# Tensor-engine issue order in the fused mLSTM and LoRA loop (`turn_cd`), and a new PSUM home for the transposed gate product

A Trainium2 kernel in raw Bass, reviewed for correctness before it was run.

## The reference

~~~python
import numpy as np
import jax
import jax.numpy as jnp
def _softmax(x, axis=-1):
    return jax.nn.softmax(x, axis=axis)
def _gelu(x):
    return jax.nn.gelu(x, approximate=True)
def _silu(x):
    return jax.nn.silu(x)
def _sigmoid(x):
    return jax.nn.sigmoid(x)
def _layernorm(x, axis=-1, eps=1e-05):
    m = jnp.mean(x, axis=axis, keepdims=True)
    v = jnp.var(x, axis=axis, keepdims=True)
    return (x - m) / jnp.sqrt(v + eps)
def _scatter_add(tgt, idx, src, axis=0):
    return tgt.at[idx].add(src)
def _segment_sum(src, seg, n):
    return jax.ops.segment_sum(src, seg, n)
kernel_name = 'mk_xattn_ffn_d2_seqx_r4_d2b562'
def setup_inputs(seed: int=0):
    np.random.seed(seed)
    _w = jnp.asarray
    def _rec_inputs():
        import jax
        import jax.numpy as jnp
        _rk = jax.random.key(seed)
        x = -0.0002928 + 1 * jax.random.normal(jax.random.fold_in(_rk, 1), (16, 128, 256), jnp.float32)
        _lenS = 128 - jax.random.randint(jax.random.fold_in(_rk, 7), (16,), 0, max(1, 128 // 4) + 1, jnp.int32)
        _lenS2 = 128 - jax.random.randint(jax.random.fold_in(_rk, 8), (16,), 0, max(1, 128 // 4) + 1, jnp.int32)
        _ctx_1024P = jax.random.normal(jax.random.fold_in(_rk, 11), (16, 16, 256), jnp.float32)
        _ctx_1024c = jax.random.dirichlet(jax.random.fold_in(_rk, 511), 0.3 * jnp.ones((16,), jnp.float32), (16, 128))
        _ctx_1024t = jnp.einsum('bsk,bkd->bsd', _ctx_1024c, _ctx_1024P)
        _ctx_1024t = _ctx_1024t * jax.lax.rsqrt(jnp.mean(jnp.square(_ctx_1024t)) + 1e-12) * 0.953939
        ctx_1024 = -1.39393e-06 + 0.999914 * (_ctx_1024t + 0.3 * jax.random.normal(jax.random.fold_in(_rk, 611), (16, 128, 256), jnp.float32))
        return (x, ctx_1024)
    x, ctx_1024 = _rec_inputs()
    def _L0_xattn_setup():
        import jax, jax.numpy as jnp
        import numpy as np
        NUM_HEADS = 16
        def _split_heads(x, h):
            B, S, D = x.shape
            return x.reshape(B, S, h, D // h).transpose(0, 2, 1, 3)
        key = jax.random.key(seed)
        ks = jax.random.split(key, 7)
        B, S, D = (2, 512, 256)
        scale = 1.0 / np.sqrt(D)
        return {'queries': jax.random.normal(ks[0], (B, S, D), jnp.float32), 'keys': jax.random.normal(ks[1], (B, S, D), jnp.float32), 'values': jax.random.normal(ks[2], (B, S, D), jnp.float32), 'Wq': jax.random.normal(ks[3], (D, D), jnp.float32) * scale, 'Wk': jax.random.normal(ks[4], (D, D), jnp.float32) * scale, 'Wv': jax.random.normal(ks[5], (D, D), jnp.float32) * scale, 'Wo': jax.random.normal(ks[6], (D, D), jnp.float32) * scale}
    _L0_xattn_all = _L0_xattn_setup()
    _L0_xattn_in = {k: v for k, v in _L0_xattn_all.items() if k in ('Wq', 'Wk', 'Wv', 'Wo')}
    del _L0_xattn_all
    def _L0_ffn_setup():
        import jax, jax.numpy as jnp
        import numpy as np
        LN_EPS = 1e-05
        def layernorm(x, g, b):
            mu = jnp.mean(x, axis=-1, keepdims=True)
            var = jnp.mean((x - mu) ** 2, axis=-1, keepdims=True)
            return (x - mu) * jax.lax.rsqrt(var + LN_EPS) * g + b
        def act_quant_fake(x):
            scale = 127.0 / jnp.clip(jnp.max(jnp.abs(x), axis=-1, keepdims=True), 1e-05)
            return jnp.clip(jnp.round(x * scale), -128.0, 127.0) / scale
        def weight_quant_fake(w):
            scale = 1.0 / jnp.clip(jnp.mean(jnp.abs(w)), 1e-05)
            return jnp.clip(jnp.round(w * scale), -1.0, 1.0) / scale
        def bitlinear(x, w, b):
            dqx = act_quant_fake(x)
            dqw = weight_quant_fake(w)
            return jnp.einsum('btd,hd->bth', dqx, dqw) + b
        key = jax.random.key(seed)
        ks = jax.random.split(key, 5)
        B, T, D, H = (8, 1024, 256, 1024)
        return {'x': jax.random.normal(ks[0], (B, T, D), dtype=jnp.float32), 'ln1_g': jnp.ones((D,), jnp.float32), 'ln1_b': jnp.zeros((D,), jnp.float32), 'w1': jax.random.normal(ks[1], (H, D), dtype=jnp.float32) * (1.0 / np.sqrt(D)), 'b1': jax.random.normal(ks[2], (H,), dtype=jnp.float32) * 0.02, 'ln2_g': jnp.ones((H,), jnp.float32), 'ln2_b': jnp.zeros((H,), jnp.float32), 'w2': jax.random.normal(ks[3], (D, H), dtype=jnp.float32) * (1.0 / np.sqrt(H)), 'b2': jax.random.normal(ks[4], (D,), jnp.float32) * 0.02}
    _L0_ffn_all = _L0_ffn_setup()
    _L0_ffn_in = {k: v for k, v in _L0_ffn_all.items() if k in ('ln1_g', 'ln1_b', 'w1', 'b1', 'ln2_g', 'ln2_b', 'w2', 'b2')}
    del _L0_ffn_all
    def _L1_xattn_setup():
        import jax, jax.numpy as jnp
        import numpy as np
        B, S, DIM, NH = (2, 512, 256, 8)
        DH = DIM // NH
        GATE_SOFT_CAP = 15.0
        BACKEND_EPS = 5e-05
        NORM_EPS = 1e-06
        def _mlstm_parallel(q, k, v, i_pre, f_pre):
            log_fg = jax.nn.log_sigmoid(f_pre)
            lf_cs = jnp.cumsum(log_fg, axis=-1)
            lf = jnp.concatenate([jnp.zeros_like(lf_cs[..., :1]), lf_cs], axis=-1)
            log_d = lf[..., 1:, None] - lf[..., None, 1:] + i_pre[..., None, :]
            t_idx = jnp.arange(q.shape[2])
            mask = t_idx[:, None] >= t_idx[None, :]
            log_d = jnp.where(mask, log_d, -jnp.inf)
            m = jnp.max(log_d, axis=-1, keepdims=True)
            d_mat = jnp.exp(log_d - m)
            scores = jnp.einsum('bhtd,bhsd->bhts', q, k) * (1.0 / np.sqrt(DH))
            s_mat = scores * d_mat
            denom = jnp.maximum(jnp.abs(jnp.sum(s_mat, axis=-1, keepdims=True)), jnp.exp(-m)) + BACKEND_EPS
            return jnp.einsum('bhts,bhsd->bhtd', s_mat, v) / denom
        key = jax.random.key(seed)
        kq, kk, kv, kw = jax.random.split(key, 4)
        q = jax.random.normal(kq, (B, S, DIM), dtype=jnp.float32)
        k = jax.random.normal(kk, (B, S, DIM), dtype=jnp.float32)
        v = jax.random.normal(kv, (B, S, DIM), dtype=jnp.float32)
        ifgate_w = 0.02 * jax.random.normal(kw, (2 * NH, 3 * DIM), dtype=jnp.float32)
        ifgate_b = jnp.concatenate([jnp.full((NH,), -10.0, dtype=jnp.float32), jnp.linspace(3.0, 6.0, NH, dtype=jnp.float32)])
        outnorm_w = jnp.zeros((DIM,), dtype=jnp.float32)
        return {'q': q, 'k': k, 'v': v, 'ifgate_w': ifgate_w, 'ifgate_b': ifgate_b, 'outnorm_w': outnorm_w}
    _L1_xattn_all = _L1_xattn_setup()
    _L1_xattn_in = {k: v for k, v in _L1_xattn_all.items() if k in ('ifgate_w', 'ifgate_b', 'outnorm_w')}
    del _L1_xattn_all
    def _L1_ffn_setup():
        import jax, jax.numpy as jnp
        import numpy as np
        key = jax.random.key(seed)
        ks = jax.random.split(key, 5)
        B, S, D_in, D_out, E, R = (4, 256, 256, 256, 8, 16)
        x = jax.random.normal(ks[0], (B, S, D_in), dtype=jnp.float32)
        weight = jax.random.normal(ks[1], (D_out, D_in), dtype=jnp.float32) / np.sqrt(D_in)
        gate_w = jax.random.normal(ks[2], (E, D_in), dtype=jnp.float32) / np.sqrt(D_in)
        lora_U = jax.random.normal(ks[3], (E, R, D_in), dtype=jnp.float32) / np.sqrt(D_in)
        lora_V = jax.random.normal(ks[4], (E, D_out, R), dtype=jnp.float32) / np.sqrt(R)
        return {'x': x, 'weight': weight, 'gate_w': gate_w, 'lora_U': lora_U, 'lora_V': lora_V}
    _L1_ffn_all = _L1_ffn_setup()
    _L1_ffn_in = {k: v for k, v in _L1_ffn_all.items() if k in ('weight', 'gate_w', 'lora_U', 'lora_V')}
    del _L1_ffn_all
    return {'x': x, 'ctx_1024': ctx_1024, 'L0_xattn_Wq': _L0_xattn_in['Wq'], 'L0_xattn_Wk': _L0_xattn_in['Wk'], 'L0_xattn_Wv': _L0_xattn_in['Wv'], 'L0_xattn_Wo': _L0_xattn_in['Wo'], 'L0_ffn_ln1_g': _L0_ffn_in['ln1_g'], 'L0_ffn_ln1_b': _L0_ffn_in['ln1_b'], 'L0_ffn_w1': _L0_ffn_in['w1'], 'L0_ffn_b1': _L0_ffn_in['b1'], 'L0_ffn_ln2_g': _L0_ffn_in['ln2_g'], 'L0_ffn_ln2_b': _L0_ffn_in['ln2_b'], 'L0_ffn_w2': _L0_ffn_in['w2'], 'L0_ffn_b2': _L0_ffn_in['b2'], 'L1_xattn_ifgate_w': _L1_xattn_in['ifgate_w'], 'L1_xattn_ifgate_b': _L1_xattn_in['ifgate_b'], 'L1_xattn_outnorm_w': _L1_xattn_in['outnorm_w'], 'L1_ffn_weight': _L1_ffn_in['weight'], 'L1_ffn_gate_w': _L1_ffn_in['gate_w'], 'L1_ffn_lora_U': _L1_ffn_in['lora_U'], 'L1_ffn_lora_V': _L1_ffn_in['lora_V']}
def reference(x, ctx_1024, L0_xattn_Wq, L0_xattn_Wk, L0_xattn_Wv, L0_xattn_Wo, L0_ffn_ln1_g, L0_ffn_ln1_b, L0_ffn_w1, L0_ffn_b1, L0_ffn_ln2_g, L0_ffn_ln2_b, L0_ffn_w2, L0_ffn_b2, L1_xattn_ifgate_w, L1_xattn_ifgate_b, L1_xattn_outnorm_w, L1_ffn_weight, L1_ffn_gate_w, L1_ffn_lora_U, L1_ffn_lora_V):
    import jax
    import jax.numpy as jnp
    def _L0_xattn_ref(queries, keys, values, Wq, Wk, Wv, Wo):
        import jax, jax.numpy as jnp
        import numpy as np
        NUM_HEADS = 16
        def _split_heads(x, h):
            B, S, D = x.shape
            return x.reshape(B, S, h, D // h).transpose(0, 2, 1, 3)
        h = NUM_HEADS
        q = _split_heads(queries @ Wq, h)
        k = _split_heads(keys @ Wk, h)
        v = _split_heads(values @ Wv, h)
        dh = q.shape[-1]
        scores = jnp.einsum('bhqd,bhkd->bhqk', q, k) / jnp.sqrt(jnp.float32(dh))
        attn = jax.nn.softmax(scores, axis=-1)
        y = jnp.einsum('bhqk,bhkd->bhqd', attn, v)
        B, _, S, _ = y.shape
        y = y.transpose(0, 2, 1, 3).reshape(B, S, h * dh)
        return y @ Wo
    def _L0_ffn_ref(x, ln1_g, ln1_b, w1, b1, ln2_g, ln2_b, w2, b2):
        import jax, jax.numpy as jnp
        import numpy as np
        LN_EPS = 1e-05
        def layernorm(x, g, b):
            mu = jnp.mean(x, axis=-1, keepdims=True)
            var = jnp.mean((x - mu) ** 2, axis=-1, keepdims=True)
            return (x - mu) * jax.lax.rsqrt(var + LN_EPS) * g + b
        def act_quant_fake(x):
            scale = 127.0 / jnp.clip(jnp.max(jnp.abs(x), axis=-1, keepdims=True), 1e-05)
            return jnp.clip(jnp.round(x * scale), -128.0, 127.0) / scale
        def weight_quant_fake(w):
            scale = 1.0 / jnp.clip(jnp.mean(jnp.abs(w)), 1e-05)
            return jnp.clip(jnp.round(w * scale), -1.0, 1.0) / scale
        def bitlinear(x, w, b):
            dqx = act_quant_fake(x)
            dqw = weight_quant_fake(w)
            return jnp.einsum('btd,hd->bth', dqx, dqw) + b
        h = layernorm(x, ln1_g, ln1_b)
        h = bitlinear(h, w1, b1)
        h = jax.nn.gelu(h, approximate=False)
        h = layernorm(h, ln2_g, ln2_b)
        h = bitlinear(h, w2, b2)
        return h
    def _L1_xattn_ref(q, k, v, ifgate_w, ifgate_b, outnorm_w):
        import jax, jax.numpy as jnp
        import numpy as np
        B, S, DIM, NH = (2, 512, 256, 8)
        DH = DIM // NH
        GATE_SOFT_CAP = 15.0
        BACKEND_EPS = 5e-05
        NORM_EPS = 1e-06
        def _mlstm_parallel(q, k, v, i_pre, f_pre):
            log_fg = jax.nn.log_sigmoid(f_pre)
            lf_cs = jnp.cumsum(log_fg, axis=-1)
            lf = jnp.concatenate([jnp.zeros_like(lf_cs[..., :1]), lf_cs], axis=-1)
            log_d = lf[..., 1:, None] - lf[..., None, 1:] + i_pre[..., None, :]
            t_idx = jnp.arange(q.shape[2])
            mask = t_idx[:, None] >= t_idx[None, :]
            log_d = jnp.where(mask, log_d, -jnp.inf)
            m = jnp.max(log_d, axis=-1, keepdims=True)
            d_mat = jnp.exp(log_d - m)
            scores = jnp.einsum('bhtd,bhsd->bhts', q, k) * (1.0 / np.sqrt(DH))
            s_mat = scores * d_mat
            denom = jnp.maximum(jnp.abs(jnp.sum(s_mat, axis=-1, keepdims=True)), jnp.exp(-m)) + BACKEND_EPS
            return jnp.einsum('bhts,bhsd->bhtd', s_mat, v) / denom
        b, s, dim = q.shape
        gate_in = jnp.concatenate([q, k, v], axis=-1)
        pre = gate_in @ ifgate_w.T + ifgate_b
        pre = GATE_SOFT_CAP * jnp.tanh(pre / GATE_SOFT_CAP)
        i_pre = pre[..., :NH].transpose(0, 2, 1)
        f_pre = pre[..., NH:].transpose(0, 2, 1)
        qh = q.reshape(b, s, NH, DH).transpose(0, 2, 1, 3)
        kh = k.reshape(b, s, NH, DH).transpose(0, 2, 1, 3)
        vh = v.reshape(b, s, NH, DH).transpose(0, 2, 1, 3)
        h = _mlstm_parallel(qh, kh, vh, i_pre, f_pre)
        rrms = jax.lax.rsqrt(jnp.mean(h * h, axis=-1, keepdims=True) + NORM_EPS)
        gain = (1.0 + outnorm_w).reshape(1, NH, 1, DH)
        h = h * rrms * gain
        return h.transpose(0, 2, 1, 3).reshape(b, s, dim)
    def _L1_ffn_ref(x, weight, gate_w, lora_U, lora_V):
        import jax, jax.numpy as jnp
        import numpy as np
        scaling = 1.0 / lora_U.shape[1]
        B, S, D_in = x.shape
        xt = x.reshape(-1, D_in)
        gate = jax.nn.softmax(xt @ gate_w.T, axis=-1)
        base = xt @ weight.T
        t = jnp.einsum('nh,erh->ner', xt, lora_U)
        lora = jnp.einsum('ne,eor,ner->no', gate, lora_V, t)
        out = base + scaling * lora
        return out.reshape(B, S, -1)
    x = x + _L0_xattn_ref(_layernorm(x, axis=-1), ctx_1024, ctx_1024, L0_xattn_Wq, L0_xattn_Wk, L0_xattn_Wv, L0_xattn_Wo)
    x = x + _L0_ffn_ref(_layernorm(x, axis=-1), L0_ffn_ln1_g, L0_ffn_ln1_b, L0_ffn_w1, L0_ffn_b1, L0_ffn_ln2_g, L0_ffn_ln2_b, L0_ffn_w2, L0_ffn_b2)
    x = x + _L1_xattn_ref(_layernorm(x, axis=-1), ctx_1024, ctx_1024, L1_xattn_ifgate_w, L1_xattn_ifgate_b, L1_xattn_outnorm_w)
    x = x + _L1_ffn_ref(_layernorm(x, axis=-1), L1_ffn_weight, L1_ffn_gate_w, L1_ffn_lora_U, L1_ffn_lora_V)
    return x
_drawn_inputs = setup_inputs
def setup_inputs(seed=0):
    import zlib
    import numpy as np
    out = dict(_drawn_inputs(seed))
    spreads = {'L0_ffn_ln1_g': (1.0, 0.2),
     'L0_ffn_ln1_b': (0.0, 0.1),
     'L0_ffn_ln2_g': (1.0, 0.2),
     'L0_ffn_ln2_b': (0.0, 0.1),
     'L1_xattn_outnorm_w': (0.0, 0.1)}
    factors = {'L0_ffn_b1': 2.799,
     'L0_ffn_b2': 3.796,
     'L1_ffn_gate_w': 5.731,
     'L1_ffn_lora_U': 3.982,
     'L1_ffn_lora_V': 3.971}
    for name, (base, spread) in spreads.items():
        noise = np.random.default_rng([zlib.crc32(name.encode()), seed]).standard_normal(out[name].shape)
        drawn = base * np.exp(spread * noise) if base else spread * noise
        out[name] = jnp.asarray(drawn.astype(out[name].dtype))
    for name, factor in factors.items():
        out[name] = (out[name] * factor).astype(out[name].dtype)
    return out
~~~

## The kernel before

This version passed the check below.

Parts that the change does not touch are left out, as marked.

~~~python
from contextlib import ExitStack
import concourse.bass as bass
from concourse import mybir
F32 = mybir.dt.float32
BF16 = mybir.dt.bfloat16
ALU = mybir.AluOpType
ACT = mybir.ActivationFunctionType
AX_X = mybir.AxisListType.X
NB, S, D = 16, 128, 256
KC = D // 128
H0, DH0 = 16, 16
H1, DH1 = 8, 32
F = 1024
FC = F // 128
E, R = 8, 16
ER = E * R
NM = D + ER + E
EPS = 1e-5
MAGIC = 12582912.0
PARTS = 3
STACK = 6 * DH0
LOADED = 7 * 16
STORED = 2 * 16
GP = 2
NG = NB // GP
# ... lines 26 to 28 left out
def peeled(t, n, unroll, stages):
    return [Turn(b, b % unroll, b // unroll) if 0 <= b < n else None for b in range(t, t - stages, -1)]
def pipeline(eng, n, unroll, stages, turn, head=4, first=0, tail=True):
    for t in range(first, n + stages - 1 if tail else n):
        turn(*peeled(t, n, unroll, stages))
def done(eng, sem, at, count, per=1, extra=0):
# ... lines 35 to 50 left out
def build(nc, A):
    ctx = ExitStack()
    with ctx:
        def sb(name, shape, dt=F32):
            return ctx.enter_context(nc.sbuf_tensor(name, shape, dt))
        def sem(name):
            return ctx.enter_context(nc.semaphore(name))
        scr_q = nc.dram_tensor("scr_q", [NG, PARTS, GP, 128, KC * S], BF16, kind="Internal").ap()
        scr_k = nc.dram_tensor("scr_k", [NG, PARTS, GP, 128, KC * S], BF16, kind="Internal").ap()
        X = sb("X", [128, NB, D])
        CTXT = sb("CTXT", [128, KC, NB * S])
        QT = sb("QT", [128, KC, NB * S])
# ... lines 63 to 67 left out
        wg = sb("wg", [128, 2 * KC + KC, 2 * H1])
        wd = sb("wd", [128, KC, NM]); wlv = sb("wlv", [ER, D])
        rows = sb("rows", [128, 4 * D + 2 * H1 + 3 * F])
        ln1g, ln1b, b2r, gain = [rows[:, i * D:(i + 1) * D] for i in range(4)]
        ln2g, ln2b, b1r = [rows[:, 4 * D + i * F:4 * D + (i + 1) * F] for i in range(3)]
        gbias = rows[:, 4 * D + 3 * F:]
        identf = sb("identf", [128, 128]); identb = sb("identb", [128, 128], BF16)
        upper = sb("upper", [128, 128]); maskb = sb("maskb", [128, 128], BF16)
        onesf = sb("onesf", [128, 128]); mhalf = sb("mhalf", [128, H1])
# ... lines 77 to 99 left out
        PS = ctx.enter_context(nc.psum_tensor("PS", [128, 8, 512], F32))
# ... lines 101 to 144 left out
        PRET = w1f[:].rearrange("p c n -> p (c n)")[0:2 * H1, :]
# ... lines 146 to 164 left out
        APARTS = sb("APARTS", [128, 4, S], BF16); MPARTS = sb("MPARTS", [128, 4, S], BF16)
# ... lines 166 to 172 left out
        smT = [lnb[i][:].rearrange("p c t -> p (c t)") for i in range(2)]
        yTc = sb("yTc", [128, 512]); yc = [sb(f"yc{i}", [128, H1, DH1 + 1]) for i in range(2)]; den = sb("den", [128, H1, 4])
        hd = [sb(f"hd{i}", [128, D]) for i in range(2)]
        hv = [hd[i][:].rearrange("p (h e) -> p h e", h=H1) for i in range(2)]
# ... lines 177 to 180 left out
        c_arg = sem("c_log_d_ready"); c_s = sem("c_scores_ready"); c_d = sem("c_d_ready")
        c_sm = sem("c_weights_ready"); c_pv = sem("c_pv_done"); c_yT = sem("c_yT_ready")
        c_t4 = sem("c_y_transposed"); c_ch = sem("c_norm_chain")
        c_ms = sem("c_meansq_ready"); c_sq = sem("c_squares_ready"); c_y = sem("c_y_ready"); c_yg = sem("c_gained_ready")
        c_rr = sem("c_rrms_ready"); c_x = sem("c_x_updated"); c_hd = sem("c_heads_ready")
# ... lines 186 to 188 left out
        esum = sb("esum", [128, 1])
        gt = sb("gt", [128, ER]); gtT = sb("gtT", [ER, S]); ngm = sb("ngm", [128, 1])
        outb = [rest[i][:, 0:D] for i in range(2)]
        d_c1 = sem("d_ln_chain"); d_w = sem("d_variance_ready"); d_r = sem("d_rstd_ready"); d_p = sem("d_power_ready")
        d_n = sem("d_ln_ready"); d_t = sem("d_ln_transposed"); d_xT = sem("d_xT_ready")
        d_m = sem("d_products_done"); d_mx = sem("d_gate_max_ready"); d_e = sem("d_gate_exp_ready")
        d_c2 = sem("d_gate_chain"); d_g = sem("d_gated_ready"); d_gt = sem("d_gated_transposed")
        d_gT = sem("d_gatedT_ready"); d_l = sem("d_lora_done"); d_o = sem("d_out_ready")
        d_st = [sem(f"d_stored{i}") for i in range(2)]
        block = ctx.enter_context(nc.Block())
        @block.sync
        def _(sp):
# ... lines 201 to 207 left out
            def load_weights(part):
# ... lines 209 to 212 left out
                elif part == 2:
                    sp.dma_start(w2f[:], chunks(A["w2T"])).then_inc(s_w12[1], 16)
                else:
                    sp.dma_start(wg[:], chunks(A["wg"])).then_inc(s_w, 16)
                    sp.dma_start(wd[:], chunks(A["wd"])).then_inc(s_w, 16)
                    sp.dma_start(wlv[:], A["loraV"]).then_inc(s_w, 16)
            def store_parts(g):
                sp.wait_ge(p_low, g + 1)
# ... lines 221 to 277 left out
        def _(pool):
# ... lines 279 to 284 left out
            step(gp.memset(mhalf[:], -0.5))
            step(gp.memset(identf[:], 0.0))
            step(gp.affine_select(out=identf[:], in_=identf[:], compare_op=ALU.not_equal, fill=1.0, base=0,
                                  pattern=[[-1, 128]], channel_multiplier=1))
            gp.memset(junk[:, 0:2], 0.0).then_inc(s_const, 1)
# ... lines 290 to 300 left out
            step(gp.memset(onesf[:], 1.0))
            step(gp.tensor_copy(identb[:], identf[:]))
            gp.memset(junk[:, 0:2], 0.0).then_inc(s_const, 1)
            pool.wait_ge(s_const, 2)
# ... lines 305 to 310 left out
            for k in range(PARTS):
                step(gp.tensor_copy(sel[:, k, :, k, :], identf[:].rearrange("p (b h) -> p b h", b=NB)))
            step(gp.memset(rowsel[:], 0.0))
            for k in range(4):
# ... lines 315 to 325 left out
            def ternary_step(step):
# ... lines 327 to 332 left out
                elif step % 3 == 1:
                    tlink(gp.tensor_scalar(w, w, MAGIC, -1.0, ALU.subtract, ALU.max))
                else:
                    gp.tensor_scalar(q, w, 1.0, None, ALU.min).then_inc(s_tern, 1)
            def scale_rows(i):
# ... lines 338 to 350 left out
            pool.wait_ge(s_rows, 16)
            pipeline(pool, NB, 4, 4, turn_a, tail=False)
            def turn_b(tau, _a, _b, p, q, _c, _d, e, _f, _g):
                if q:
# ... lines 355 to 393 left out
        def _(dve):
# ... lines 395 to 451 left out
            def sum_weights():
                dve.wait_ge(s_rows, 16)
                dve.wait_ge(s_w, 16 * 3)
                wlink(v.tensor_scalar(gain, gain, 1.0, None, ALU.add))
                wlink(v.tensor_scalar(wlv[:], wlv[:], 1.0 / R, None, ALU.mult))
                wlink(v.tensor_tensor(wg[:, KC:2 * KC, :], wg[:, KC:2 * KC, :], wg[:, 2 * KC:3 * KC, :], ALU.add))
            cl = Chain(dve, l_c, 7)
            def take_max(f, hg):
# ... lines 460 to 462 left out
                v.tensor_reduce(negm[f.slot % 2][:, 4 * hg:4 * hg + 4], PS[:, 2 + hg % 2, :].rearrange("p (h k) -> p h k", h=4),
                                AX_X, ALU.max, negate=True).then_inc(a_mx, 1)
            def normalise(c):
                y4 = PS[:, 6, :].rearrange("p (h e) -> p h e", h=H0)
# ... lines 467 to 493 left out
            def ln1_scale(d, centred):
# ... lines 495 to 503 left out
                dve.wait_ge(l_c, h1)
                top = cl.mark(v.tensor_reduce(z[:, 4:5], u1[d.b], AX_X, ALU.max, apply_absolute_value=True))
                dve.wait_ge(l_c, top)
                unit = cl.mark(v.tensor_scalar(unit1[:, d.b:d.b + 1], z[:, 4:5], 1e-5, 1.0 / 127.0, ALU.max, ALU.mult))
# ... lines 508 to 566 left out
            def turn_b(tau, _a, b, _p, _q, c, d, _e, _f, g):
                if c:
                    q3.start(c)
                    zc = sm3[c.slot % 2]
                    dve.wait_ge(b_h2, c.b + 1)
                    top = q3.mark(v.tensor_reduce(zc[:, 0:1], n2[c.slot], AX_X, ALU.max, apply_absolute_value=True))
                if g:
                    dve.wait_ge(b_pre, g.b + 1)
# ... lines 575 to 599 left out
                if b or d:
                    spreads(b, d, tau)
            pipeline(dve, NB, 4, 4, turn_a, tail=False)
            turn_a(*peeled(NB, NB, 4, 4))
            first, last, before_last = Turn(0, 0, 0), Turn(NB - 1, 3, 3), Turn(NB - 2, 2, 3)
# ... lines 605 to 667 left out
            def turn_cd(_n, a, b, c, _e, d):
# ... lines 669 to 677 left out
                if d:
                    k2.start(d)
                    dve.wait_ge(d_m, d.b + 1)
                    v.tensor_reduce(ngm[:], PS[:, 7, D + ER:NM], AX_X, ALU.max, negate=True).then_inc(d_mx, 1)
                    dve.wait_ge(d_e, d.b + 1)
                    d_inv = k2.mark(v.reciprocal(ginv[:], esum[:]))
                    done(dve, d_gt, d, 0)
                    dve.wait_ge(d_c2, d_inv)
                    v.scalar_tensor_tensor(out=gt[:].rearrange("p (e r) -> p e r", e=E),
                                           in0=PS[:, 7, D:D + ER].rearrange("p (e r) -> p e r", e=E),
                                           scalar=ginv[:], in1=eD[:].unsqueeze(2).to_broadcast([128, E, R]),
                                           op0=ALU.mult, op1=ALU.mult).then_inc(d_g, 1)
                    k2.end()
                if a:
# ... lines 692 to 698 left out
                if d:
                    dve.wait_ge(d_l, d.b + 1)
                    if d.b >= 2:
                        dve.wait_ge(d_st[d.slot % 2], d.b // 2 * 16)
# ... lines 703 to 748 left out
        def _(act):
            s = nc.scalar
            def turn_p(_st, f, b):
                def high(n, ready, bank, buf):
                    act.wait_ge(ready, b.b + 1)
                    flat = [buf[b.slot % 2][:, i].rearrange("p j (c t) -> p j c t", c=KC) for i in range(2)]
                    s.activation(flat[0], PS[:, bank + b.slot % 2, :].rearrange("p (c j t) -> p j c t", c=KC, j=GP),
                                 ACT.Copy).then_inc(p_hi, 1)
                    return flat[1]
                def middle(n, mid):
                    act.wait_ge(p_rest, b.b * 2 + n + 1)
                    s.activation(mid, rest[n][:].rearrange("p (j c t) -> p j c t", j=GP, c=KC), ACT.Copy).then_inc(p_mid, 1)
                if b:
                    if not (isinstance(b.b, int) and b.b < 2):
                        act.wait_ge(p_stored[b.slot % 2], (b.used * 2 + b.slot // 2) * STORED)
                    mid_k = high(0, p_k, 4, kpart)
                if f:
                    act.wait_ge(p_tr, f.b + 1)
                    done(act, p_q, f, -1)
                    s.activation(lnT[f.slot % 2][:].rearrange("p c t -> p (c t)"), PS[:, f.slot % 2, :], ACT.Copy).then_inc(p_lnT, 1)
                if b:
                    mid_q = high(1, p_q, 2, qpart)
# ... lines 771 to 779 left out
            def columns(a):
                act.wait_ge(b_t1, a.b + 1)
                done(act, b_m1, a, 0)
                s.activation(hT[:].rearrange("p c t -> p (c t)"), PS[:, 4, 0:256], ACT.Copy, bias=-MAGIC).then_inc(b_hT, 1)
            def level(e):
                act.wait_ge(l_c, e.b * 7 + 7)
                s.activation(u1[e.b], u1[e.b], ACT.Copy, scale=sm1[e.slot % 2][:, 6:7], bias=MAGIC).then_inc(l_u, 1)
            def turn_a(f, b, c, _d, e):
                def exp(hg):
# ... lines 789 to 797 left out
                if c:
                    act.wait_ge(a_t2, c.b + 1)
                    done(act, a_o, c, 0)
                    s.activation(yT2[:].rearrange("p c t -> p (c t)"), PS[:, 7, 0:256], ACT.Copy).then_inc(a_yT2, 1)
                if b:
                    exp(3)
                    act.wait_ge(a_pv, b.b * 4 + 4)
                    done(act, a_t4, b, 0)
                    s.activation(yT[:], PS[:, 5, :], ACT.Copy).then_inc(a_yT, 1)
                if f:
                    act.wait_ge(a_vm, f.b + 1)
                    done(act, a_pv, f, -1, 4)
                    s.activation(vx[f.slot % 2][:, :, 0:DH0], PS[:, 4, 0:256].rearrange("p (h e) -> p h e", h=H0),
                                 ACT.Copy).then_inc(a_v, 1)
                    if isinstance(f.b, int) and f.b in (3, 4):
                        weight_sum(f.b - 3)
                if e:
                    level(e)
            pipeline(act, NB, 4, 5, turn_a, tail=False)
            def gelu(b):
                act.wait_ge(b_hb, b.b + 1)
                done(act, b_n2, b, -1)
                s.activation(gl[b.slot], hb[b.slot], ACT.Gelu, scale=wmean[:, 0:1]).then_inc(b_gl, 1)
            def turn_b(tau, a, b, p, _q, c, d, e, f, _g):
                if d:
                    act.wait_ge(b_t8, d.b + 1)
                    done(act, b_m2, d, 0)
                    s.activation(h2T[:].rearrange("p c t -> p (c t)"), PS[:, 5:7, :].rearrange("p a n -> p (a n)"),
                                 ACT.Copy, bias=-MAGIC).then_inc(b_h2T, 1)
                if a:
                    columns(a)
                if c:
                    if c.b == 0:
                        act.wait_ge(s_tern, 2)
                    act.wait_ge(b_s3, c.b + 1)
                    done(act, b_t8, c, 0)
                    s.activation(u2, n2[c.slot], ACT.Copy, scale=sm3[c.slot % 2][:, 3:4], bias=MAGIC).then_inc(b_u2, 1)
                if f:
                    act.wait_ge(b_t3, f.b + 1)
                    s.activation(QT[:, :, f.b * S:(f.b + 1) * S], PS[:, 7, 0:256].rearrange("p (c t) -> p c t", c=KC),
                                 ACT.Copy).then_inc(b_QT, 1)
                if b:
                    gelu(b)
                if p:
                    act.wait_ge(b_sh, tau - 1)
                    done(act, b_u2, p, -1)
                    s.activation(n2[p.slot], gl[p.slot], ACT.Identity, scale=rs23[tau % 2][:, 0:1],
                                 bias=sh23[tau % 2][:, 0:1]).then_inc(b_n2, 1)
                if e:
                    act.wait_ge(b_sh, tau - 1)
                    done(act, b_t3, e, 0)
                    s.activation(n3[:], X[:, e.b, :], ACT.Identity, scale=rs23[tau % 2][:, 1:2],
                                 bias=sh23[tau % 2][:, 1:2]).then_inc(b_n3, 1)
            turn_a(*peeled(NB, NB, 4, 5))
            columns(Turn(1, 1, 0))
            gelu(Turn(0, 0, 0))
            turn_a(*peeled(NB + 1, NB, 4, 5))
            turn_b(2, *peeled(2, NB, 4, 9))
            turn_a(*peeled(NB + 2, NB, 4, 5))
            turn_b(3, *peeled(3, NB, 4, 9))
            turn_a(*peeled(NB + 3, NB, 4, 5))
            for tau in range(4, NB + 8):
                turn_b(tau, *peeled(tau, NB, 4, 9))
            act.wait_ge(g_pre, 1)
            s.activation(th[:], preg[:], ACT.Tanh, scale=1.0 / 15.0).then_inc(g_th, 1)
            act.wait_ge(g_th, 1)
            s.activation(eg[:], th[:, :, H1:2 * H1], ACT.Exp, scale=-15.0).then_inc(g_act, 1)
            act.wait_ge(g, 1)
            s.activation(spg[:], ug[:], ACT.Ln).then_inc(g_act, 1)
            act.wait_ge(g_sel, 1)
            s.activation(APARTS[:], PS[:, 4, :].rearrange("p (g s) -> p g s", g=4), ACT.Copy).then_inc(g_AP, 1)
            act.wait_ge(g_pre, 3)
            s.activation(EM[:].rearrange("p b h -> p (b h)"), Mt[:], ACT.Exp, scale=-1.0).then_inc(g_act, 1)
            def turn_cd(n, a, b, c, e, d):
                def exp(half):
                    act.wait_ge(c_arg, n.b * 2 + half + 1)
                    done(act, c_sm, n, -1, 2, half + 1)
                    s.activation(dT[half], PS[:, half, :], ACT.Exp).then_inc(c_d, 1)
                if d:
                    act.wait_ge(d_mx, d.b + 1)
                    done(act, d_g, d, 0)
                    s.activation(eD[:], PS[:, 7, D + ER:NM], ACT.Exp, bias=ngm[:], accum_out=esum[:]).then_inc(d_e, 1)
                if b:
                    act.wait_ge(c_t4, b.b + 1)
                    done(act, c_yg, b, -1)
                    done(act, c_ms, b, -1)
                    s.activation(yc[b.slot % 2][:], PS[:, 0, :].rearrange("p (h e) -> p h e", h=H1)[:, :, 0:DH1 + 1],
                                 ACT.Copy).then_inc(c_y, 1)
                    act.wait_ge(c_y, b.b + 1)
                    s.activation(hsq[b.slot % 2][:].rearrange("p (h e) -> p h e", h=H1), yc[b.slot % 2][:, :, 0:DH1],
                                 ACT.Square).then_inc(c_sq, 1)
                if e:
                    act.wait_ge(d_t, e.b + 1)
                    done(act, d_m, e, 0)
                    s.activation(xT[:].rearrange("p c t -> p (c t)"), PS[:, 1, 0:256], ACT.Copy).then_inc(d_xT, 1)
                if d:
                    act.wait_ge(d_gt, d.b + 1)
                    done(act, d_l, d, 0)
                    s.activation(gtT[:], PS[:, 6, 0:128], ACT.Copy).then_inc(d_gT, 1)
                if n:
                    exp(0)
                if a:
                    act.wait_ge(c_pv, a.b + 1)
                    done(act, c_t4, a, 0)
                    s.activation(yTc[:], PS[:, 6, :], ACT.Copy).then_inc(c_yT, 1)
                if n:
                    exp(1)
                if c:
                    act.wait_ge(d_r, c.b + 1)
                    done(act, d_t, c, 0)
                    s.activation(nd[:], X[:, c.b, :], ACT.Identity, scale=smd[c.slot % 2][:, 3:4],
                                 bias=smd[c.slot % 2][:, 5:6]).then_inc(d_n, 1)
            pipeline(act, NB, 4, 6, turn_cd)
        @block.tensor
        def _(pe):
            t = nc.tensor
            pe.wait_ge(s_const, 1)
            pe.wait_ge(s_wqk, 16)
            def turn_p(_st, f, b):
                def project(w, rhs, bank, s_out):
                    for oc in range(KC):
                        for kc in range(KC):
                            last = t.matmul(PS[:, bank + b.slot % 2, oc * 256:(oc + 1) * 256],
                                            w[:, kc, oc * 128:(oc + 1) * 128], rhs(kc), start=(kc == 0), stop=(kc == KC - 1))
                    last.then_inc(s_out, 1)
                if b:
                    pe.wait_ge(p_x[b.slot], 32 * (b.used + 1))
                    done(pe, p_rest, b, -1, 2)
                    project(wk, lambda kc: CTXT[:, kc, bass.ds(b.b * GP * S, GP * S)], 4, p_k)
                if f:
                    pe.wait_ge(p_ln, f.b + 1)
                    done(pe, p_lnT, f, -1)
                    for i in range(GP):
                        for c in range(KC):
                            last = t.transpose(PS[:, f.slot % 2, c * 256 + i * S:c * 256 + (i + 1) * S],
                                               lnb[f.slot % 2][:, i, c * 128:(c + 1) * 128], identf[:])
                    last.then_inc(p_tr, 1)
                if b:
                    pe.wait_ge(p_lnT, b.b + 1)
                    project(wq, lambda kc: lnT[b.slot % 2][:, kc, :], 2, p_q)
            pipeline(pe, NG, 4, 3, turn_p)
            pe.wait_ge(p_rest, 2 * NG)
            pe.wait_ge(s_const, 2)
            pe.wait_ge(s_wvo, 16)
            def columns(a):
                if a.b == 0:
                    pe.wait_ge(a_v, NB)
                pe.wait_ge(l_u, a.b + 1)
                done(pe, b_hT, a, 0)
                for i in range(KC):
                    last = t.transpose(PS[:, 4, i * 128:(i + 1) * 128], u1[a.b][:, i * 128:(i + 1) * 128], identf[:])
                last.then_inc(b_t1, 1)
            def up(a):
                if a.b == 0:
                    pe.wait_ge(a_mx, 4 * NB)
                    pe.wait_ge(s_tern, 1)
                pe.wait_ge(b_hT, a.b + 1)
                done(pe, b_hb, a, 0)
                for n in range(2):
                    for kc in range(KC):
                        last = t.matmul(PS[:, 2 + n, :], hT[:, kc, :], w1q[:, kc, n * 512:(n + 1) * 512],
                                        start=(kc == 0), stop=(kc == KC - 1))
                last.then_inc(b_m1, 1)
            def turn_a(f, b, c):
                def shifted(hg):
                    pe.wait_ge(a_mx, b.b * 4 + hg + 1)
                    done(pe, a_e, b, 0, 4, hg - 1)
                    for j in range(4):
                        h = 4 * hg + j
                        block = PS[:, hg % 2, j * 128:(j + 1) * 128]
                        t.matmul(block, kst[b.slot][0:STACK, h, :], qst[b.slot][0:STACK, h, :], start=True, stop=False)
                        last = t.matmul(block, negm[b.slot % 2][:, h:h + 1].to_broadcast([128, 128]), identb[:],
                                        start=False, stop=True)
                    last.then_inc(a_s2, 1)
                def for_max(hg):
                    done(pe, a_mx, f, 0, 4, hg - 1)
                    for j in range(4):
                        h = 4 * hg + j
                        last = t.matmul(PS[:, 2 + hg % 2, j * 128:(j + 1) * 128], qst[f.slot][0:STACK, h, :],
                                        kst[f.slot][0:STACK, h, :], start=True, stop=True)
                    last.then_inc(a_s1, 1)
                def pv(hg):
                    pe.wait_ge(a_e, b.b * 4 + hg + 1)
                    if hg == 0:
                        pe.wait_ge(a_v, b.b + 1)
                        done(pe, a_yT, b, 0)
                    for j in range(4):
                        h = 4 * hg + j
                        last = t.matmul(PS[32 * j:32 * j + 32, 5, hg * 128:(hg + 1) * 128], vx[b.slot % 2][:, h, :],
                                        pT[:, hg, j * 128:(j + 1) * 128], start=True, stop=True)
                    last.then_inc(a_pv, 1)
                if c:
                    pe.wait_ge(a_yT, c.b + 1)
                    done(pe, a_y, c, 0)
                    for i in range(4):
                        last = t.transpose(PS[:, 6, i * 128:(i + 1) * 128], yT[:, i * 128:(i + 1) * 128], identf[:])
                    last.then_inc(a_t4, 1)
                    if c.b == NB - 1:
# ... lines 996 to 1010 left out
                if c:
                    pe.wait_ge(a_y, c.b + 1)
                    done(pe, a_x, c, 0)
                    if isinstance(c.b, int) and c.b == 3:
                        pe.wait_ge(s_wsum, 2)
                        t.matmul(PS[:, 7, 0:2], onesf[:], wabs[:], start=True, stop=True).then_inc(s_wtot, 1)
                        pe.wait_ge(s_wq, 1)
                    for i in range(KC):
                        last = t.transpose(PS[:, 7, i * 128:(i + 1) * 128], yb[:, i * 128:(i + 1) * 128], identf[:])
                    last.then_inc(a_t2, 1)
                if b:
# ... lines 1022 to 1036 left out
                if c:
                    pe.wait_ge(a_yT2, c.b + 1)
                    for kc in range(KC):
                        last = t.matmul(PS[:, 7, 256:512], yT2[:, kc, :], wo[:, kc, :],
                                        start=(kc == 0), stop=(kc == KC - 1))
                    last.then_inc(a_o, 1)
            pipeline(pe, NB, 4, 3, turn_a, head=8, tail=False)
            def turn_b(a, _b, _p, _q, c, d, _e, f, _g):
                if a:
                    columns(a)
                if f:
                    if f.b == 0:
                        pe.wait_ge(a_x, NB)
                    pe.wait_ge(b_n3, f.b + 1)
                    done(pe, b_QT, f, 0)
                    for i in range(KC):
                        last = t.transpose(PS[:, 7, i * 128:(i + 1) * 128], n3[:, i * 128:(i + 1) * 128], identf[:])
                    last.then_inc(b_t3, 1)
                if d:
                    if d.b == 0:
                        pe.wait_ge(s_tern, 2)
                        pe.wait_ge(a_e, 4 * NB)
                    pe.wait_ge(b_h2T, d.b + 1)
                    done(pe, b_x, d, 0)
                    for i in range(FC):
                        last = t.matmul(PS[:, 0, 0:256], h2T[:, i, :], w2q[:, i, :], start=(i == 0), stop=(i == FC - 1))
                    last.then_inc(b_m2, 1)
                if c:
                    if c.b == 0:
                        pe.wait_ge(a_yT, NB)
                        pe.wait_ge(a_y, NB)
                    pe.wait_ge(b_u2, c.b + 1)
                    done(pe, b_h2T, c, 0)
                    for i in range(FC):
                        last = t.transpose(PS[:, 5 + i // 4, (i % 4) * 128:(i % 4 + 1) * 128],
                                           u2[:, i * 128:(i + 1) * 128], identf[:])
                    last.then_inc(b_t8, 1)
                if f:
                    if f.b == 0:
                        pe.wait_ge(s_wq, 6)
                    pe.wait_ge(b_QT, f.b + 1)
                    done(pe, b_PRE, f, 0)
                    for i in range(2 * KC):
                        src = QT if i < KC else CTXT
                        last = t.matmul(PS[0:2 * H1, 1, 0:S], wg[:, i, :], src[:, i % KC, f.b * S:(f.b + 1) * S],
                                        start=(i == 0), stop=(i == 2 * KC - 1))
                    last.then_inc(b_pre, 1)
                if a:
                    up(a)
            turn_a(*peeled(NB, NB, 4, 3))
            columns(Turn(1, 1, 0))
            turn_a(*peeled(NB + 1, NB, 4, 3))
            for tau in range(2, NB + 8):
                turn_b(*peeled(tau, NB, 4, 9))
            pe.wait_ge(b_PRE, NB)
            for b in range(NB):
                last = t.transpose(PS[:, 0, b * 16:(b + 1) * 16], PRET[:, b * S:(b + 1) * S], identf[0:16, 0:16])
            last.then_inc(g_tp, 1)
            If = Ig[:].rearrange("p b h -> p (b h)"); spf = spg[:].rearrange("p b h -> p (b h)")
            pe.wait_ge(g_pre, 2)
            t.matmul(PS[:, 1, 0:128], If, identf[:], start=True, stop=False)
            t.matmul(PS[:, 1, 0:128], spf, upper[:], start=False, stop=True)
            t.matmul(PS[:, 1, 256:384], upper[:], spf, start=True, stop=True).then_inc(g_pe, 1)
            pe.wait_ge(g, 6)
            t.transpose(PS[:, 1, 128:256], MT[:], identf[:]).then_inc(g_tp, 1)
            for n, parts_ready, steps in ((0, g_a, 4), (1, g_m, 5)):
                pe.wait_ge(parts_ready, steps)
                for q in range(4):
                    for k in range(PARTS):
                        last = t.matmul(PS[:, 4 + n, q * 128:(q + 1) * 128],
                                        sel[:, k, 4 * q:4 * q + 4].rearrange("p b s h -> p (b s h)"), part[n][:, k, :],
                                        start=(k == 0), stop=(k == PARTS - 1))
                last.then_inc(g_sel, 1)
            def turn_cd(n, a, b, _c, e, d):
                def log_d(half):
                    if n.b == 0 and half == 0:
                        pe.wait_ge(g_AP, 1)
                        pe.wait_ge(g_pre, 4)
                    done(pe, c_d, n, -1, 2, half + 1)
                    if half == 0:
                        done(pe, c_y, n, -1)
                    else:
                        done(pe, d_xT, n, -3)
                    hs = n.slot * H1 + 4 * half
                    bank = PS[:, half, :]
                    t.matmul(bank, identb[:], maskb[:].unsqueeze(1).to_broadcast([128, 4, 128]), start=True, stop=False)
                    for j in range(4):
                        t.matmul(bank[:, j * 128:(j + 1) * 128], rowsel[:, hs + j:hs + j + 1].to_broadcast([128, 128]),
                                 MPARTS[:, n.used, :], start=False, stop=False, skip_group_check=True)
                    t.matmul(bank, APARTS[:, n.used, :], rowsel[:, hs:hs + 4].unsqueeze(2).to_broadcast([128, 4, 128]),
                             start=False, stop=True).then_inc(c_arg, 1)
                def exps_read(half):
                    pe.wait_ge(c_d, a.b * 2 + half + 1 if a else 2 * NB)
                if b:
                    pe.wait_ge(c_yT, b.b + 1)
                    exps_read(0)
                    for i in range(4):
                        last = t.transpose(PS[:, 0, i * 128:(i + 1) * 128], yTc[:, i * 128:(i + 1) * 128], identf[:])
                    last.then_inc(c_t4, 1)
                if a:
                    done(pe, c_sm, a, 0, 2)
                    for c in range(KC):
                        for j in range(4):
                            rows32 = slice(32 * j, 32 * j + 32)
                            last = t.matmul(PS[:, 2 + j, c * 128:(c + 1) * 128], CTXT[rows32, c, a.b * S:(a.b + 1) * S],
                                            QT[rows32, c, a.b * S:(a.b + 1) * S], start=True, stop=True)
                    last.then_inc(c_s, 1)
                if e:
                    pe.wait_ge(d_n, e.b + 1)
                    exps_read(1)
                    for i in range(KC):
                        last = t.transpose(PS[:, 1, i * 128:(i + 1) * 128], nd[:, i * 128:(i + 1) * 128], identf[:])
                    last.then_inc(d_t, 1)
                if d:
                    pe.wait_ge(d_g, d.b + 1)
                    pe.wait_ge(c_yT, b.b + 1 if b else NB)
                    t.transpose(PS[:, 6, 0:128], gt[:], identf[:]).then_inc(d_gt, 1)
                if n:
                    log_d(0)
                if d:
                    pe.wait_ge(d_gT, d.b + 1)
                    t.matmul(PS[:, 7, 0:D], gtT[:], wlv[:], start=False, stop=True, skip_group_check=True).then_inc(d_l, 1)
                if a:
                    pe.wait_ge(c_ld[a.slot % 2], 16 * (a.b // 2 + 1))
                    pe.wait_ge(c_sm, a.b * 2 + 2)
                    for h in range(H1):
                        last = t.matmul(PS[64 * (h % 2):64 * (h % 2) + 64, 6, (h // 2) * 128:(h // 2 + 1) * 128],
                                        vx2[a.slot % 2][:, h, :], smT[h // 4][:, (h % 4) * 128:(h % 4 + 1) * 128],
                                        start=True, stop=True)
                    last.then_inc(c_pv, 1)
                if n:
                    log_d(1)
                if e:
                    pe.wait_ge(d_xT, e.b + 1)
                    done(pe, d_o, e, 0)
                    for kc in range(KC):
                        last = t.matmul(PS[:, 7, 0:NM], xT[:, kc, :], wd[:, kc, :], start=(kc == 0), stop=(kc == KC - 1))
                    last.then_inc(d_m, 1)
            pipeline(pe, NB, 4, 6, turn_cd)
def kernel(**inputs):
    import numpy as np
    import concourse.bacc as bacc
    from concourse.bass_utils import run_bass_kernel_spmd as run
    a = {k: np.asarray(v) for k, v in inputs.items()}
    def t2(w):
        return np.ascontiguousarray(w.T)
    def by_dim(w):
        return w.reshape(D, 2, 8, DH0).transpose(0, 1, 3, 2).reshape(D, D)
    wv = a["L0_xattn_Wv"].reshape(D, 2, 8, DH0).transpose(0, 2, 1, 3).reshape(D, D)
    wo = a["L0_xattn_Wo"].reshape(2, 8, DH0, D).transpose(1, 0, 2, 3).reshape(D, D)
    lora_u = a["L1_ffn_lora_U"].reshape(ER, D)
    arrays = {
        "x": a["x"], "ctx": a["ctx_1024"], "ctxT": t2(a["ctx_1024"].reshape(NB * S, D)),
        "wqk": np.concatenate([by_dim(a["L0_xattn_Wq"]), by_dim(a["L0_xattn_Wk"])], axis=1),
        "wvo": np.concatenate([wv, wo], axis=1),
        "w1T": t2(a["L0_ffn_w1"]), "w2T": t2(a["L0_ffn_w2"]), "wg": t2(a["L1_xattn_ifgate_w"]),
        "rows": np.concatenate([a["L0_ffn_ln1_g"], a["L0_ffn_ln1_b"], a["L0_ffn_b2"], a["L1_xattn_outnorm_w"],
                                a["L0_ffn_ln2_g"], a["L0_ffn_ln2_b"], a["L0_ffn_b1"], a["L1_xattn_ifgate_b"]]),
        "wd": np.concatenate([t2(a["L1_ffn_weight"]), t2(lora_u), t2(a["L1_ffn_gate_w"])], axis=1),
        "loraV": np.ascontiguousarray(a["L1_ffn_lora_V"].transpose(0, 2, 1)).reshape(ER, D),
    }
    nc = bacc.Bacc("TRN2", target_bir_lowering=False, num_devices=1)
    arrays = {k: np.ascontiguousarray(v) for k, v in arrays.items()}
    aps = {k: nc.dram_tensor("in_" + k, v.shape, mybir.dt.from_np(v.dtype), kind="ExternalInput").ap() for k, v in arrays.items()}
    aps["out"] = nc.dram_tensor("out", [NB, S, D], F32, kind="ExternalOutput").ap()
    build(nc, aps)
    return run(nc, [{"in_" + k: v for k, v in arrays.items()}], core_ids=[0]).results[0]["out"]
~~~

## The change

The change reorders the tensor engine's work in `turn_cd` so that it waits less in each trip. The scores of item `a` are issued first, the `gt` transpose moves behind `log_d(0)`, and the LoRA product moves behind the value product. To free bank 6 from the `gt` transpose, its result goes to columns 256:384 of bank 1, beside the 256 columns used by the `nd` transposes. The scalar engine's `gtT` copy reads from the new place, and the value product gets its own `c_yT` wait for bank 6.

~~~diff
--- before.py
+++ after.py
@@ -892,9 +892,9 @@
                     s.activation(xT[:].rearrange("p c t -> p (c t)"), PS[:, 1, 0:256], ACT.Copy).then_inc(d_xT, 1)
                 if d:
                     act.wait_ge(d_gt, d.b + 1)
                     done(act, d_l, d, 0)
-                    s.activation(gtT[:], PS[:, 6, 0:128], ACT.Copy).then_inc(d_gT, 1)
+                    s.activation(gtT[:], PS[:, 1, 256:384], ACT.Copy).then_inc(d_gT, 1)
                 if n:
                     exp(0)
                 if a:
                     act.wait_ge(c_pv, a.b + 1)
@@ -1126,45 +1126,46 @@
                     t.matmul(bank, APARTS[:, n.used, :], rowsel[:, hs:hs + 4].unsqueeze(2).to_broadcast([128, 4, 128]),
                              start=False, stop=True).then_inc(c_arg, 1)
                 def exps_read(half):
                     pe.wait_ge(c_d, a.b * 2 + half + 1 if a else 2 * NB)
-                if b:
-                    pe.wait_ge(c_yT, b.b + 1)
-                    exps_read(0)
-                    for i in range(4):
-                        last = t.transpose(PS[:, 0, i * 128:(i + 1) * 128], yTc[:, i * 128:(i + 1) * 128], identf[:])
-                    last.then_inc(c_t4, 1)
                 if a:
                     done(pe, c_sm, a, 0, 2)
                     for c in range(KC):
                         for j in range(4):
                             rows32 = slice(32 * j, 32 * j + 32)
                             last = t.matmul(PS[:, 2 + j, c * 128:(c + 1) * 128], CTXT[rows32, c, a.b * S:(a.b + 1) * S],
                                             QT[rows32, c, a.b * S:(a.b + 1) * S], start=True, stop=True)
                     last.then_inc(c_s, 1)
+                if b:
+                    pe.wait_ge(c_yT, b.b + 1)
+                    exps_read(0)
+                    for i in range(4):
+                        last = t.transpose(PS[:, 0, i * 128:(i + 1) * 128], yTc[:, i * 128:(i + 1) * 128], identf[:])
+                    last.then_inc(c_t4, 1)
                 if e:
                     pe.wait_ge(d_n, e.b + 1)
                     exps_read(1)
                     for i in range(KC):
                         last = t.transpose(PS[:, 1, i * 128:(i + 1) * 128], nd[:, i * 128:(i + 1) * 128], identf[:])
                     last.then_inc(d_t, 1)
-                if d:
-                    pe.wait_ge(d_g, d.b + 1)
-                    pe.wait_ge(c_yT, b.b + 1 if b else NB)
-                    t.transpose(PS[:, 6, 0:128], gt[:], identf[:]).then_inc(d_gt, 1)
                 if n:
                     log_d(0)
                 if d:
-                    pe.wait_ge(d_gT, d.b + 1)
-                    t.matmul(PS[:, 7, 0:D], gtT[:], wlv[:], start=False, stop=True, skip_group_check=True).then_inc(d_l, 1)
+                    pe.wait_ge(d_g, d.b + 1)
+                    exps_read(1)
+                    t.transpose(PS[:, 1, 256:384], gt[:], identf[:]).then_inc(d_gt, 1)
                 if a:
                     pe.wait_ge(c_ld[a.slot % 2], 16 * (a.b // 2 + 1))
                     pe.wait_ge(c_sm, a.b * 2 + 2)
+                    pe.wait_ge(c_yT, a.b)
                     for h in range(H1):
                         last = t.matmul(PS[64 * (h % 2):64 * (h % 2) + 64, 6, (h // 2) * 128:(h // 2 + 1) * 128],
                                         vx2[a.slot % 2][:, h, :], smT[h // 4][:, (h % 4) * 128:(h % 4 + 1) * 128],
                                         start=True, stop=True)
                     last.then_inc(c_pv, 1)
+                if d:
+                    pe.wait_ge(d_gT, d.b + 1)
+                    t.matmul(PS[:, 7, 0:D], gtT[:], wlv[:], start=False, stop=True, skip_group_check=True).then_inc(d_l, 1)
                 if n:
                     log_d(1)
                 if e:
                     pe.wait_ge(d_xT, e.b + 1)
~~~

## The check

The check is the build for the chip, then a run in the instruction-level simulator with its race detector on. The run must end, and the outputs must be finite and agree with the reference within bounds. The ways it can end:

A. it passes
B. a data race: two accesses to the same memory (SBUF, PSUM or DRAM) that nothing orders, a PSUM bank conflict among them
C. a semaphore race: a wait that different increments can meet, or an increment or clear that is not ordered with a wait and can change what the wait sees
D. deadlock or hang: instructions wait on each other for ever, whether the build finds the cycle, the simulator stops, or the run times out
E. NaN or inf turns up in an output or on the way
F. wrong values: finite, but they differ from the reference by more than the check allows
G. a read of memory that was never written or still holds another tile's data, or an access out of bounds
H. the build refuses the kernel: no space, an operand or instruction that the hardware rules do not allow, or a check of the builder such as low-precision accumulation
I. the chip stops the program with an error

## The review, before the run

Numbering: in trip t, n=t, a=t-1, b=t-2, c=t-3, e=t-4, d=t-5, with t from 0 to 20. Items e and d are both live in trips 5 to 19. The body of `done` is not shown; its uses fit a wait for `(at.b + count) * per + extra`.

**Bank 1 (least trusted).** It now has four uses per trip.
- PE writes the `nd` transposes to 0:256 and increments `d_t`.
- ACT copies 0:256 to `xT` and increments `d_xT`.
- PE writes the `gt` transpose to 256:384 and increments `d_gt`; ACT copies that to `gtT`.
- `log_d(1)` writes the whole bank, and `exp(1)` reads it.

The `gt` transpose waits on `pe.wait_ge(d_g, d.b + 1)` and `exps_read(1)`. The second covers the previous trip's `exp(1)` read. Neither covers this trip's `xT` copy.
- `d_g` comes from DVE after `d_m`, `d_e` and the reciprocal. ACT raises `d_e` at the top of its trip, before the `xT` copy.
- `log_d(0)` adds `done(pe, c_y, n, -1)`. ACT raises `c_y` before the square, and the square precedes the `xT` copy.
- After `d_xT`, ACT's next signal is `d_gT`, which itself needs `d_gt`.
- DVE's `turn_cd` names its e argument `_e`, so a route through DVE is very unlikely.

PE waits for this item's `d_xT` only in `log_d(1)` and before the `d_m` matmuls, both later. So the PE write to bank 1 and the ACT read of bank 1 are unordered from trip 5 (e=1, d=0). The columns are disjoint, but bank and partitions are the same. The Trainium skill's "PSUM — Partial Sum Buffer" page says a TensorE write and a ScalarE access to one bank and quadrant collide even at different columns, and that the guard must be by bank.

Overlap in time is plausible too. After `c_y`, ACT still has a 256-element square and a 256-element copy, roughly 0.7 to 0.8 µs. PE has `log_d(0)`, about 1536 streamed columns or 0.64 µs warm, and then the `gt` transpose. Before the change this transpose lay in bank 6 behind `c_yT`, so the question did not arise.

**Rest of bank 1.** `log_d(1)` follows the `d_gT` wait that now precedes the LoRA product, and it has `done(pe, d_xT, n, -3)`, which equals e.b+1. Safe.

**Bank 0.** The `yTc` transposes wait on `exps_read(0)`; `log_d(0)` waits for `c_y` at n-1, which is b+1. Safe.

**Bank 6.** The value product waits `c_yT >= a.b`, so the previous `yTc` copy is finished. `gt` no longer uses this bank. Safe.

**Banks 2 to 5.** The scores moved earlier, but `done(pe, c_sm, a, 0, 2)` asks for 2a, which PE already met before the previous value product. Safe.

**Bank 7.** The LoRA product waits on `d_gT`. DVE and ACT finished their gate reads before `d_g`. The next `d_m` waits on `d_o`. The accumulation bits from the last `d_m` still stand. Safe.

**SBUF.** `gt` is guarded by `d_gt`, `gtT` by `d_l`, `xT` by `d_m`, `nd` by `d_t` and `yTc` by `c_t4`. All are unchanged and still sufficient.

**Deadlock.** `d_g` needs `d_m` and the previous item's `d_gt` from the last trip, and ACT's early `d_e`. ACT blocks on `d_gt` before `exp(0)`, and PE reaches that transpose without needing this trip's `exp(0)`. The value product needs `c_sm` at 2a+2; DVE produces it after `d_g` and before it waits on `d_l`. No cycle found. In trip 20, `exps_read(1)` asks for 32 and 32 increments exist.

**Counts, shapes, numerics.** Each moved instruction keeps one increment per item. `gt` and `gtT` are 128 by 128 fp32, and 256:384 lies inside the bank. Arithmetic is unchanged. The transpose clears written bits in bank 1 but not data, and `log_d(1)` starts afresh.

Chances: A 12%, B 80%, C 1%, D 3%, E 0.5%, F 1.5%, G 1%, H 0.5%, I 0.5%.
Forecast: B.

## The result

The version failed with a data race.

~~~text
PsumBankConflict: PSUM bank conflict (core 0): Activation READ(PS) and the earlier PE WRITE(PS) both use PSUM bank 1, partitions 0-31, and nothing orders them: the earlier instruction is PE instruction #1934 and engine Activation is only synchronized with PE instructions through #1927. Two engines may not access one 2048-byte PSUM bank within the same 32-partition quadrant at the same time, reads included and whether or not their bytes overlap (here partitions 0-127 on PE and 0-127 on Activation): the bank is one single-ported RAM per partition and the hardware does not arbitrate. On trn2 the NEFF runs to completion and NRT reports TRAINIUM_NC_ERROR_TYPE_PSUM_COLLISION (NRT_EXEC_COMPLETED_WITH_ERR, code 1004), a colliding read can return corrupted data and a colliding Activation or DVE write is mostly dropped; measured for every pairing of a PE write, an Activation read or write and a DVE read or write in one block, clean across quadrants and across banks. Order the two with a semaphore wait, or put them on different banks. (neuron-cc's scheduler fences such pairs, in a pass concourse does not run; Tile serializes the accesses to each PSUM bank.)
Prior Instruction I-6684 :  PE Matmult wait:S[c_d_ready]>=10 out=[dt.float32@PS_set+768:[[4096, 128], [1, 128]]] in=[dt.float32@identf_set:[[128, 128], [1, 128]], dt.float32@gt_set:[[128, 128], [1, 128]]] start_tensor_calc=True stop_tensor_calc=True is_transpose=True tile_size=(128, 128) tile_position=(0, 0)  update:S[d_gated_transposed]++1
Current Instruction I-3716 : ACT Activation wait:S[d_products_done]>=1 out=[dt.float32@xT_set:[[256, 128], [1, 256]]] in=[dt.float32@PS_set+512:[[4096, 128], [1, 256]], 0, 1, 0] func=ActivationFunctionType.Copy  update:S[d_xT_ready]++1
~~~

## The repair

A later version passed the same check. Against the failing version:

~~~diff
--- before.py
+++ after.py
@@ -1146,18 +1146,20 @@
                     exps_read(1)
                     for i in range(KC):
                         last = t.transpose(PS[:, 1, i * 128:(i + 1) * 128], nd[:, i * 128:(i + 1) * 128], identf[:])
                     last.then_inc(d_t, 1)
                 if n:
                     log_d(0)
                 if d:
                     pe.wait_ge(d_g, d.b + 1)
                     exps_read(1)
+                    if e:
+                        pe.wait_ge(d_xT, e.b + 1)
                     t.transpose(PS[:, 1, 256:384], gt[:], identf[:]).then_inc(d_gt, 1)
                 if a:
                     pe.wait_ge(c_ld[a.slot % 2], 16 * (a.b // 2 + 1))
                     pe.wait_ge(c_sm, a.b * 2 + 2)
                     pe.wait_ge(c_yT, a.b)
                     for h in range(H1):
                         last = t.matmul(PS[64 * (h % 2):64 * (h % 2) + 64, 6, (h // 2) * 128:(h // 2 + 1) * 128],
                                         vx2[a.slot % 2][:, h, :], smT[h // 4][:, (h % 4) * 128:(h % 4 + 1) * 128],
                                         start=True, stop=True)
~~~

## Why

**The fault.** Two accesses to PSUM bank 1 in the same trip have no order between them.
- The tensor engine writes it in `t.transpose(PS[:, 1, 256:384], gt[:], identf[:]).then_inc(d_gt, 1)`.
- The scalar engine reads it in `s.activation(xT[:].rearrange("p c t -> p (c t)"), PS[:, 1, 0:256], ACT.Copy).then_inc(d_xT, 1)`.

The columns differ, but the bank and the partitions are the same. In the version that passed, this transpose went to `PS[:, 6, 0:128]`, away from the `xT` copy.

**The trip.** In trip t, n=t, a=t-1, b=t-2, e=t-4 and d=t-5. The message shows the transpose with `wait:S[c_d_ready]>=10`. That is `exps_read(1)`, which asks for `a.b * 2 + half + 1`, so a=4 and t=5. The copy shows `wait:S[d_products_done]>=1`, which fits `done(act, d_m, e, 0)` with e=1, also t=5. This is the first trip that holds both e and d. The same pair occurs in every trip from 5 to 19.

**Why nothing orders them.** The tool says that Activation is synchronized with PE only through #1927, while the write is #1934. The gap matches the code. The last `nd` transpose raises `d_t`, which the scalar engine waits for before the copy. After it come the six matmuls of `log_d(0)` (one mask, four `rowsel`, one `APARTS`), and the seventh instruction is the `gt` transpose.

On the tensor engine's side, the waits in front of the transpose do not reach this trip's `xT` copy.
- `exps_read(1)` covers the read by `exp(1)` in the previous trip.
- `d_g` follows `d_e`, which the scalar engine raises at the top of its trip, before the copy.
- `log_d(0)` waits on `c_y`, which is raised before the square and so also before the copy.

The first tensor-engine wait on `d_xT` in the trip is `done(pe, d_xT, n, -3)` in `log_d(1)`, which comes after the transpose; the `d_gT` wait before the LoRA product, which the copy also precedes on the scalar engine, comes after it too. In the simulated run the transpose write came first and the copy followed it with no order.

**The repair.** The two added lines, `if e:` and `pe.wait_ge(d_xT, e.b + 1)`, place the copy before the transpose. This is a cure, because `d_xT` is incremented by the copy itself. The guard is sound. In trip 20, e is absent and there is no copy in that trip; the last one, e=15, was already awaited in trip 19 before the `wd` matmuls.

The new wait closes no cycle. In scalar-engine order the `xT` copy stands before `act.wait_ge(d_gt, d.b + 1)`. In tensor-engine order the `nd` transposes that feed the copy stand before the new wait. The scalar engine can therefore raise `d_xT` before it needs `d_gt`.

The repair changes nothing else. The earlier scores, the later LoRA product, the `c_yT` wait before the value product and the new read address of `gtT` all stay, and that version passed. None of them had to be undone.

**Not settled.** No timing is shown, so it is open how much of any gain from the reordering the extra wait gives back. It is also open whether the two accesses would overlap on a chip in any given trip. The body of `done` and much of the vector engine's code are left out, but the tool's report excludes an ordering path through them.

## On a chip

Yes, wherever the two accesses overlap in time. The Trainium skill's PSUM page and the tool message both say that a tensor-engine write and a scalar-engine read of one bank and quadrant collide even at disjoint columns: the run ends with status 1004 and the read, here `xT`, can return wrong data. Whether they overlap on a chip in this kernel was not run.

## The review in hindsight

The review was right in letter, place and trip. The deciding step was to list what the two waits before the moved transpose cover: "Neither covers this trip's `xT` copy." It then followed `d_g` back to `d_e`, and `c_y` back to the line before the square, and found that both are raised too early in the scalar engine's trip. It also guarded by bank and did not accept the disjoint columns as protection.

Its "e=1, d=0" in trip 5 agrees with the semaphore values in the message. The estimate of overlap from microseconds was not needed, since the check failed on missing order. The route through the vector engine was dismissed as "very unlikely" from the name `_e`; the tool's report bears that out.

## What to carry to other kernels

When a result is moved into unused columns of another PSUM bank, list every access by another engine to that whole bank (in the same partition quadrants) in the same trip and in the neighbouring trips, and find the wait that orders each one, because disjoint columns do not protect. For each wait already in front of the moved instruction, work out which trip and which instruction its increment comes from. A wait that covers the previous trip's reader says nothing of a reader in this trip. When adding the missing wait, check that the signalling engine raises it before it waits for anything that the waiting engine produces after that wait.
